# A change to a kernel

A Trainium2 kernel in raw Bass. Each change is traced through the code before it is run; then its result is given, and at the end why.

## The inputs

From the reference program:

~~~python
kernel_name = 'mk_vit_tower_cls_d1_tok_img768_r4_59e121'
~~~

The reference program's inputs, by name, type and shape:

~~~text
x: float32 [4, 3, 512, 192]
cls_tok: float32 [1, 1, 192]
L0_tok_freq_bands: float32 [6]
L0_tok_W: float32 [192, 6912]
L0_attn_norm1_w: float32 [192]
L0_attn_norm2_w: float32 [192]
L0_attn_wq: float32 [192, 512]
L0_attn_wk: float32 [192, 512]
L0_attn_wv: float32 [192, 192]
L0_attn_wo: float32 [192, 192]
L0_attn_bo: float32 [192]
L0_attn_u_param: float32 [8, 64]
L0_attn_v_param: float32 [8, 64]
L0_attn_w_pos: float32 [8, 64, 32]
L0_attn_w1: float32 [192, 384]
L0_attn_b1: float32 [384]
L0_attn_w2: float32 [384, 192]
L0_attn_b2: float32 [192]
L0_ffn_W1_w: float32 [192, 576]
L0_ffn_W1_b: float32 [576]
L0_ffn_W2_w: float32 [192, 192]
L0_ffn_W2_b: float32 [192]
L0_ffn_r_w: float32 [192, 8]
L0_ffn_r_b: float32 [8]
L0_ffn_fc_w: float32 [8, 192, 768]
L0_ffn_fc_b: float32 [8, 768]
L0_ffn_proj_w: float32 [8, 768, 192]
L0_ffn_proj_b: float32 [8, 192]
L0_ffn_ln1_w: float32 [192]
L0_ffn_ln1_b: float32 [192]
L0_ffn_ln2_w: float32 [192]
L0_ffn_ln2_b: float32 [192]
~~~

## The kernel

This version passes the check below. Parts that the changes do not touch are left out, as marked.

~~~python
from contextlib import ExitStack
import math
import numpy as np
import concourse.bass as bass
from concourse import mybir
ALU = mybir.AluOpType
ACT = mybir.ActivationFunctionType
AX = mybir.AxisListType
F32 = mybir.dt.float32
F32R = mybir.dt.float32r
BF16 = mybir.dt.bfloat16
U32 = mybir.dt.uint32
B = 4
# ... lines 14 to 34 left out
EXPERTS, TOPK, HID = 8, 2, 4 * D
HC = HID // 128
# ... lines 37 to 50 left out
def embed_phase(nc, s):
# ... lines 52 to 71 left out
    with ExitStack() as ctx:
# ... lines 73 to 102 left out
        def _(sp):
# ... lines 104 to 133 left out
            for r in range(s.RING):
                sp.dma_start(s.shear[r, 0:TILE].rearrange("r (a c) -> r a c", a=6),
                             zero[:, :].unsqueeze(1).broadcast_to([TILE, 6, s.PITCH // 6])).then_inc(zeroed, 16)
# ... lines 137 to 145 left out
        def _(pool):
# ... lines 147 to 154 left out
            for b in range(B):
                pool.wait_ge(tokens_done, b * 4 + 4)
                pool.wait_ge(kept, b * 16 + 16)
                pool.tensor_tensor(base[:, :, :], tokens[:, :, :], b2_rows[:, :].unsqueeze(1).broadcast_to([128, 4, D]), ALU.add).then_inc(base_set, 1)
        @block.vector
        def _(dve):
# ... lines 161 to 163 left out
            def shift(b, g, first):
# ... lines 165 to 173 left out
                dve.tensor_scalar(near[:, r, 0:n, :], x[:, c0:c0 + n, :], freq[:, u:u + 1], MAGIC, ALU.mult, ALU.add).then_inc(shifted, 1)
# ... lines 175 to 178 left out
            def reduce(b, g, first):
# ... lines 180 to 184 left out
                dve.scalar_tensor_tensor(out=turn[:, r, 0:n, :], in0=x[:, c0:c0 + n, :], scalar=freq[:, u:u + 1], in1=near[:, r, 0:n, :],
                                         op0=ALU.mult, op1=ALU.subtract).then_inc(turn_done, 1)
# ... lines 187 to 199 left out
            def take_sums(i):
# ... lines 201 to 204 left out
                for m in range(4):
                    dve.wait_ge(stated, i * 8 + m + 1)
                    dve.tensor_tensor(tokens[:, m, :], tokens[:, m, :], sums[m][:, D:2 * D], ALU.add).then_inc(tokens_done, 1)
# ... lines 208 to 215 left out
            def normalize(i):
# ... lines 217 to 220 left out
                for m in range(4):
                    dve.tensor_scalar(s.y[:, bass.ds(i, 1), m, :].rearrange("p b n -> p (b n)"), tokens[:, m, :], mean_var[:, m, 0:1], inv[:, 0, m:m + 1],
                                      ALU.subtract, ALU.mult).then_inc(y_ready, 1)
                dve.wait_ge(h1_flipped, i * 2 + 2)
                for m in range(4):
                    dve.tensor_scalar(h1_tok[:, m, :], tokens[:, m, :], mean_var[:, m, 0:1], inv[:, 1, m:m + 1],
                                      ALU.subtract, ALU.mult).then_inc(h1_ready, 1)
# ... lines 228 to 232 left out
            def cls_norm():
# ... lines 234 to 236 left out
                for k, row in enumerate((s.y_cls[:, :], cls_row[:, 1, :])):
                    dve.tensor_scalar(row, cls_row[:, 0, :], cls_mean_var[:, 0:1], cls_inv[:, k:k + 1],
                                      ALU.subtract, ALU.mult).then_inc(cls_rows, 1)
            def image(b, first=False, more=True):
                for g in range(NE):
# ... lines 242 to 247 left out
                    elif more:
# ... lines 249 to 252 left out
                    elif more:
# ... lines 254 to 271 left out
            for c in range(2):
                dve.tensor_scalar(s.h1T[0:DC, c, :, 0:1], cls_col[:, c:c + 1].unsqueeze(2).broadcast_to([DC, B, 1]), norm1[:, c:c + 1],
                                  None, ALU.mult).then_inc(cls_set, 1)
# ... lines 275 to 277 left out
            image(B - 1, more=False)
# ... lines 279 to 413 left out
def attention_phase(nc, s):
# ... lines 415 to 418 left out
    RT, MR, TT = 4, 5, LATE + 1
# ... lines 420 to 427 left out
    RING = s.RING
# ... lines 429 to 437 left out
    stored, bias_in = [sem(f"stored{i}") for i in range(RING)], [sem(f"bias_in{i}") for i in range(MR)]
    (total_inv, weighed, values_done, values_out, wo_done, image_done, pad_set) = (
        sem("total_inv"), sem("weighed"), sem("values_done"), sem("values_out"), sem("wo_done"), sem("image_done"),
# ... lines 441 to 453 left out
    with ExitStack() as ctx:
# ... lines 455 to 475 left out
        def _(sp):
# ... lines 477 to 482 left out
            def image(b, more):
                for g in range(NG + LAG):
                    if g < NG:
                        i0, r = TILES[g % NT]
                        x = g % RING
                        if g >= RING:
                            sp.wait_ge(bias_in[(g - RING) % MR], 16 * (b * (NG // MR) + (g - RING) // MR + 1))
# ... lines 490 to 496 left out
                    if g >= LAG:
# ... lines 498 to 505 left out
                        sp.dma_start(bias[0:r, h % MR, 0:L],
                                     row.rearrange("(r c) -> r c", r=r)[:, 0:L]).then_inc(bias_in[h % MR], 16)
                if more:
# ... lines 509 to 518 left out
        def _(pool):
# ... lines 520 to 529 left out
            def image(b, more):
                for g in range(NG):
# ... lines 532 to 534 left out
                    pool.tensor_scalar(row, row, inv[0:TILES[g % NT][1], g % TT:g % TT + 1], 1.0, ALU.mult,
                                       ALU.mult).then_inc(weighed, 1)
                    if more and EARLY_TILES.get(g - 2) in (0, 1):
# ... lines 538 to 544 left out
        def _(pe):
# ... lines 546 to 564 left out
            def image(b, more):
# ... lines 566 to 604 left out
                def flip(g):
                    i0, r = TILES[g % NT]
                    pe.wait_ge(weighed, b * NG + g + 1)
# ... lines 608 to 656 left out
                for g in range(NG):
# ... lines 658 to 665 left out
                    for w in range(2):
                        if more and g - w in EARLY_TILES:
                            early_product(EARLY_TILES[g - w], w)
                if more:
                    early_product(LAST_EARLY, 0)
                flip(NG - 3)
                if more:
# ... lines 673 to 689 left out
        def _(act):
# ... lines 691 to 713 left out
            def image(b, more):
# ... lines 715 to 743 left out
                for g in range(NG):
# ... lines 745 to 752 left out
                    if more and g - 2 in EARLY_TILES:
# ... lines 754 to 759 left out
                if more:
# ... lines 761 to 775 left out
        def _(dve):
# ... lines 777 to 816 left out
            def image(b, more):
# ... lines 818 to 824 left out
                def add_bias(g):
                    i0, r = TILES[g % NT]
                    dve.wait_ge(scores_done, b * NG + g + 1)
                    dve.wait_ge(bias_in[g % MR], 16 * (b * (NG // MR) + g // MR + 1))
# ... lines 829 to 831 left out
                    dve.tensor_tensor_reduce(halves(scores[0:r, g % TT, 0:PADL]), psum2(score_pair(g), r),
                                             halves(bias[0:r, g % MR, :]), -1.0 / 8, BIG, ALU.add, ALU.min,
# ... lines 834 to 847 left out
                for g in range(NG):
# ... lines 849 to 855 left out
                    if more and g - 2 in EARLY_TILES:
                        take(b + 1, EARLY_TILES[g - 2], 2)
                    if more and g == 29:
# ... lines 859 to 862 left out
                if more:
                    take(b + 1, LAST_EARLY, 2)
                for w in range(2):
# ... lines 866 to 868 left out
                    dve.tensor_tensor(y, pairs[0][w][:, 0:2 * D].rearrange("p (m n) -> p m n", m=2), y, ALU.add).then_inc(image_done, 1)
# ... lines 870 to 881 left out
class GlobalNorm:
# ... lines 883 to 907 left out
    def vector(self, dve):
        dve.wait_ge(self.mean_done, 1)
        dve.tensor_reduce(self.mean[:, :], self.m_ps, AX.X, ALU.add).then_inc(self.mean_out, 1)
        dve.wait_ge(self.mean_out, 1)
        dve.tensor_scalar(self.spread[:, :, :], self.means, self.mean[:, :], None, ALU.subtract).then_inc(self.spread_set, 1)
        dve.tensor_scalar(self.neg_mean[:, :], self.mean[:, :], -1.0, None, ALU.mult).then_inc(self.mean_out, 1)
        dve.wait_ge(self.spread_set, 1)
        dve.tensor_tensor(self.spread[:, :, :], self.spread[:, :, :], self.spread[:, :, :], ALU.mult).then_inc(self.spread_set, 1)
        dve.wait_ge(self.spread_set, 2)
        dve.tensor_tensor(self.spread[:, :, :], self.spread[:, :, :], self.variances, ALU.add).then_inc(self.spread_set, 1)
        dve.wait_ge(self.var_done, 1)
        dve.tensor_reduce(self.rstd[:, :], self.v_ps, AX.X, ALU.add).then_inc(self.var_out, 1)
# ... lines 920 to 922 left out
        dve.tensor_scalar(self.scale[:, :], self.weight[:, :], self.rstd[:, :], None, ALU.mult).then_inc(self.scaled, 1)
        dve.wait_ge(self.mean_out, 2)
        dve.wait_ge(self.scaled, 1)
        dve.scalar_tensor_tensor(out=self.shift[:, :], in0=self.scale[:, :], scalar=self.neg_mean[:, :], in1=self.bias[:, :],
                                 op0=ALU.mult, op1=ALU.add).then_inc(self.shifted, 1)
        dve.wait_ge(self.shifted, 1)
def tail_phase(nc, s):
# ... lines 930 to 932 left out
    squared_a, squared_d, rooted, inverted, scaled, flipped1, x_hi, x_lo = (
        sem("squared_a"), sem("squared_d"), sem("rooted"), sem("inverted"), sem("scaled"), sem("flipped1"), sem("x_hi"), sem("x_lo"))
# ... lines 935 to 938 left out
    gram_done, gram_out, keyed, keyed_out, gated, masked, exp_done, inverted_w, weighed, turned, turned_out, mixed, mixed_out = (
        sem("gram_done"), sem("gram_out"), sem("keyed"), sem("keyed_out"), sem("gated"), sem("masked"), sem("exp_done"),
        sem("inverted_w"), sem("weighed"), sem("turned"), sem("turned_out"), sem("mixed"), sem("mixed_out"))
# ... lines 942 to 955 left out
    with ExitStack() as ctx:
# ... lines 957 to 1009 left out
        def _(pool):
# ... lines 1011 to 1015 left out
            for n, (ap, value) in enumerate(consts):
                if n == 6:
                    pool.wait_ge(c_out, 1)
                    pool.wait_ge(rows_in, 32)
                    pool.tensor_tensor(s.h_cls[:, :], s.h_cls[:, :], c_y[:, :], ALU.add).then_inc(cls_based, 1)
                    pool.wait_ge(cls_based, 1)
                    pool.tensor_tensor(s.h_cls[:, :], s.h_cls[:, :], b2_rows[0:B, :], ALU.add).then_inc(cls_based, 1)
# ... lines 1023 to 1026 left out
        def _(pe):
# ... lines 1028 to 1044 left out
            def up(b, w):
                n = 2 * b + w
                pe.wait_ge(x_lo, b * 2 + 2)
                for m in range(MC):
                    if n * MC + m >= 2:
                        pe.wait_ge(gelu_done, n * MC + m - 1)
                    for t, (pw, px) in enumerate(TERMS):
                        for c in range(2):
                            mm = pe.matmul(bank[UP[(n * MC + m) % 2]][:, 0:N // 2], w1_parts[0:DC + c, pw, c, 128 * m:128 * m + 128],
                                           x[0:DC + c, b % 2, px, c, N // 2 * w:N // 2 * w + N // 2], start=t == c == 0, stop=t == 2 and c == 1)
                    mm.then_inc(up_done, 1)
# ... lines 1056 to 1064 left out
            def down(b, w):
                n = 2 * b + w
                pe.wait_ge(hidden_lo, n + 1)
                for j in range(2):
                    for m in range(MC):
                        for t, (ph, pw) in enumerate(TERMS):
                            mm = pe.matmul(bank[DOWN][:, D * j:D * j + D], hidden[:, w, ph, m, 128 * j:128 * j + 128], w2_parts[:, pw, m, :],
                                           start=m == t == 0, stop=m == MC - 1 and t == 2)
                mm.then_inc(down_done, 1)
# ... lines 1074 to 1113 left out
            def turn(b):
                for c in range(2):
                    pe.wait_ge(weighed, b * 2 + c + 1)
# ... lines 1117 to 1156 left out
            up(0, 0)
            flip1(1)
            up(0, 1)
# ... lines 1160 to 1162 left out
            down(0, 0)
            up(1, 0)
            pe.wait_ge(added_h, 1)
            down(0, 1)
            pe.wait_ge(c_gelu_done, 1)
            cls_down()
            up(1, 1)
# ... lines 1170 to 1173 left out
            down(1, 0)
# ... lines 1175 to 1181 left out
            down(1, 1)
            gates_of(0)
            up(2, 0)
            up(2, 1)
# ... lines 1186 to 1191 left out
            down(2, 0)
# ... lines 1193 to 1199 left out
            down(2, 1)
# ... lines 1201 to 1204 left out
            up(3, 0)
            up(3, 1)
# ... lines 1207 to 1211 left out
            down(3, 0)
# ... lines 1213 to 1219 left out
            down(3, 1)
# ... lines 1221 to 1260 left out
        def _(act):
# ... lines 1262 to 1266 left out
            def split_x(b):
                for c in range(2):
# ... lines 1269 to 1271 left out
                    act.activation(x[0:DC, b % 2, 0, c, :], bank[P0[c]][0:DC, :], ACT.Copy, scale=norm2[:, c:c + 1]).then_inc(x_hi, 1)
# ... lines 1273 to 1383 left out
        def _(dve):
            def square(b, into):
                for m in range(4):
                    dve.tensor_tensor_reduce(into[:, m, 0:D], s.y[:, b, m, :], s.y[:, b, m, :], 1.0, 0.0, ALU.mult, ALU.add,
# ... lines 1388 to 1392 left out
            def scale(b):
                if b:
                    dve.wait_ge(flipped1, 2 * b)
                for m in range(4):
                    dve.tensor_scalar(yn[:, m, :], s.y[:, b, m, :], inv[:, b, m:m + 1], None, ALU.mult).then_inc(scaled, 1)
            def split_x(b):
                for c in range(2):
                    dve.wait_ge(x_hi, b * 2 + c + 1)
                    dve.scalar_tensor_tensor(out=x[0:DC, b % 2, 1, c, :], in0=bank[P0[c]][0:DC, :], scalar=norm2[:, c:c + 1],
                                             in1=x[0:DC, b % 2, 0, c, :].bitcast(F32), op0=ALU.mult, op1=ALU.subtract).then_inc(x_lo, 1)
# ... lines 1403 to 1405 left out
            def add_y(b):
                dve.wait_ge(h_in[b], 16)
                dve.tensor_tensor(s.h[:, b], s.h[:, b], s.y[:, b], ALU.add).then_inc(based, 1)
            def add_h(b, w):
# ... lines 1410 to 1413 left out
                dve.tensor_tensor(h, bank[DOWN][:, 0:2 * D].rearrange("p (m n) -> p m n", m=2), h, ALU.add).then_inc(added_h, 1)
# ... lines 1415 to 1425 left out
            def make_z(b):
# ... lines 1427 to 1432 left out
                for m in range(4):
                    dve.tensor_scalar(z_tok[:, b % 2, m, 0:D], s.h[:, b, m, :], mv4[:, m, 0:1], inv4[:, m:m + 1],
                                      ALU.subtract, ALU.mult).then_inc(z_ready, 1)
# ... lines 1436 to 1438 left out
            def mask_gates(b):
# ... lines 1440 to 1442 left out
                for c in range(2):
                    dve.tensor_tensor_reduce(weights[:, c, :], bank[CHAIN][0:DC, DC * c:DC * c + DC], mask[:, :], SCALE, BIG,
                                             ALU.add, ALU.min, least[:, c:c + 1]).then_inc(masked, 1)
            def weigh(b):
                for c in range(2):
# ... lines 1448 to 1450 left out
                    dve.tensor_scalar(weights[:, c, :], weights[:, c, :], inv_w[:, c:c + 1], None, ALU.mult).then_inc(weighed, 1)
# ... lines 1452 to 1469 left out
            def add_out(b, c, pair):
                dve.wait_ge(out_done, b * 2 + c + 1)
                y = s.yT[:, c, b, :].rearrange("p (w n) -> p w n", w=2)
                dve.scalar_tensor_tensor(out=y, in0=s.psum[:, pair[0]:pair[0] + 2, 0:HALF], scalar=cb2[:, c:c + 1], in1=y,
                                         op0=ALU.add, op1=ALU.add).then_inc(added, 1)
            def statistics(b, c):
                dve.wait_ge(added, b * 2 + c + 1)
                token_statistics(dve, s, b, c, stated, aggregated)
# ... lines 1478 to 1485 left out
            dve.tensor_scalar(c_yn[:, :], c_y[:, :], c_inv[:, :], None, ALU.mult).then_inc(c_scaled, 1)
# ... lines 1487 to 1492 left out
            for c in range(2):
                dve.wait_ge(c_x_hi, 2)
                dve.scalar_tensor_tensor(out=c_x[0:DC, 1, c, :], in0=bank[CHAIN][0:DC, B * c:B * c + B], scalar=norm2[:, c:c + 1],
                                         in1=c_x[0:DC, 0, c, :].bitcast(F32), op0=ALU.mult, op1=ALU.subtract).then_inc(c_x_lo, 1)
# ... lines 1497 to 1510 left out
            dve.tensor_tensor(s.h_cls[:, :], bank[CHAIN][0:B, 0:D], s.h_cls[:, :], ALU.add).then_inc(c_added, 1)
# ... lines 1512 to 1520 left out
            dve.tensor_scalar(c_z[:, 0:D], s.h_cls[:, :], c_mv[:, 0:1], c_inv4[:, :], ALU.subtract, ALU.mult).then_inc(c_z_ready, 1)
# ... lines 1522 to 1525 left out
            for b in range(B):
                masked_row = dve.tensor_scalar(c_mask[:, b, :], c_z[:, :], s.ident[0:B, b:b + 1], None, ALU.mult)
# ... lines 1528 to 1530 left out
            dve.tensor_copy(zT[:, 0, :, 0:1], bank[CHAIN][:, 0:B].unsqueeze(2))
            dve.tensor_copy(zT[0:64, 1, :, 0:1], bank[CHAIN][0:64, B:2 * B].unsqueeze(2)).then_inc(c_z_out, 1)
# ... lines 1533 to 1565 left out
            add_out(0, 0, UP)
# ... lines 1567 to 1569 left out
            add_out(0, 1, UP)
            statistics(0, 0)
# ... lines 1572 to 1574 left out
            statistics(0, 1)
            add_out(1, 0, UP)
            take_turn(3)
            add_out(1, 1, UP)
            take_mix(3)
            statistics(1, 0)
            statistics(1, 1)
            take_flips(2, UP)
            add_out(2, 0, P0)
            add_out(2, 1, P1)
            take_flips(3, UP)
            statistics(2, 0)
            statistics(2, 1)
            add_out(3, 0, P0)
            statistics(3, 0)
            add_out(3, 1, P1)
            statistics(3, 1)
            dve.wait_ge(aggregated, 2 * B)
def experts_phase(nc, s):
# ... lines 1594 to 1598 left out
        sem("averaged"), sem("differed"), sem("exp_sum"), sem("set_done"), sem("normed_a"), sem("normed_d"))
    fc_in, proj_in = [[sem(f"fc_in{k}{part}") for part in range(2)] for k in range(TOPK)], [sem(f"proj_in{k}") for k in range(TOPK)]
    fb_first_in, fb_in, bias_in, weighed, based = sem("fb_first_in"), sem("fb_in"), sem("bias_in"), sem("weighed"), sem("based")
    x_hi, x_lo, w_hi, w_lo = sem("x_hi"), sem("x_lo"), sem("w_hi"), sem("w_lo")
    up_done, gelu_done, hidden_hi, hidden_lo, down_done, added = (
        sem("up_done"), sem("gelu_done"), sem("hidden_hi"), sem("hidden_lo"), sem("down_done"), sem("added"))
    stated, aggregated = sem("stated"), sem("aggregated")
    GB = 3
    WIDE = HALF + 1
    PASSES, ITEMS = B * TOPK, B * TOPK * HC
    HALVES = (slice(0, HID // 2), slice(HID // 2, HID))
    TERMS = ((0, 0), (0, 1), (1, 0))
    UP, OUT = ((0, 1), (2, 3)), ((4, 5), (6, 7))
    with ExitStack() as ctx:
        sb = lambda n, sh, dt=F32: ctx.enter_context(nc.sbuf_tensor(f"e_{n}", sh, dt))
        norm = GlobalNorm(nc, s, ctx, "g1", s.ln1_w, s.ln1_b)
        ones = sb("ones", [1, 128])
        mean = sb("mean", [128, 2, B])
        score, top = sb("score", [1, B, EXPERTS]), sb("top", [1, B, 8])
        index = sb("index", [1, B * 8], U32)
        both_exps, total, inv = sb("both_exps", [1, 2, B, 8]), sb("total", [1, B]), sb("inv", [1, B])
        gates = sb("gates", [128, B, 8])
        fc, proj = sb("fc", [128, TOPK, 2, HID]), sb("proj", [128, TOPK, HC, D])
        fc_parts, fc_stack = sb("fc_parts", [128, TOPK, 2, HID], F32R), sb("fc_stack", [128, TOPK, HID], F32R)
        proj_parts, proj_stack = sb("proj_parts", [128, TOPK, 2, HC, 128], F32R), sb("proj_stack", [128, TOPK, HC, 128], F32R)
        fb, pb = sb("fb", [128, B, TOPK, HC]), sb("pb", [128, B, TOPK, 2])
        x = sb("x", [128, 2, 2, 2, PADL + 2], F32R)
        whole = sb("whole", [128, GB, PADL])
        hidden = sb("hidden", [128, 2, HC, PADL + 2], F32R)
        psum2 = lambda pair: s.psum[:, pair[0]:pair[0] + 2, 0:HALF]
        halves = lambda ap: ap.rearrange("p (w n) -> p w n", w=2)
        block = ctx.enter_context(nc.Block(no_gpsimd_drain=True))
        split = lambda n: (n // HC // TOPK, n // HC % TOPK, n % HC)
        @block.sync
        def _(sp):
            def expert(b, k):
                return sp.value_load(index[0:1, b * 8 + k:b * 8 + k + 1], min_val=0, max_val=EXPERTS - 1)
            def load(p):
                b, k = divmod(p, TOPK)
                e = expert(b, k)
                if p >= TOPK:
                    sp.wait_ge(w_lo, 3 * (p - TOPK + 1))
                for part, cols in enumerate(HALVES):
                    sp.dma_start(fc[:, k, :, cols], s.d["e_fc"][bass.ds(e, 1), :, :, cols].rearrange("e p c n -> (e p) c n")).then_inc(fc_in[k][part], 16)
                if b == 0:
                    sp.dma_start(fb[:, b, k], s.d["e_fcb"][bass.ds(e, 1)].rearrange("e p c -> (e p) c")).then_inc(fb_first_in, 16)
                sp.dma_start(proj[:, k], s.d["e_proj"][bass.ds(e, 1)].rearrange("e p c n -> (e p) c n")).then_inc(proj_in[k], 16)
            sp.wait_ge(indexed, 1)
            for k in range(TOPK):
                load(k)
            sp.wait_ge(indexed, B)
            for b in range(B):
                for k in range(TOPK):
                    e = expert(b, k)
                    sp.dma_start(pb[:, b, k], s.d["e_pb"][bass.ds(e, 1)].rearrange("e p c -> (e p) c")).then_inc(bias_in, 16)
                    if b:
                        sp.dma_start(fb[:, b, k], s.d["e_fcb"][bass.ds(e, 1)].rearrange("e p c -> (e p) c")).then_inc(fb_in, 16)
            for p in range(TOPK, PASSES):
                load(p)
        @block.gpsimd
        def _(pool):
            pool.memset(x[:, :, :, :, PADL:PADL + 2].bitcast(F32), 0.0).then_inc(set_done, 1)
            pool.wait_ge(set_done, 1)
            pool.memset(hidden[:, :, :, PADL:PADL + 2].bitcast(F32), 0.0).then_inc(set_done, 1)
            pool.wait_ge(set_done, 2)
            pool.memset(ones[:, :], 1.0).then_inc(set_done, 1)
            pool.wait_ge(set_done, 3)
        @block.tensor
        def _(pe):
            norm.tensor(pe)
            pe.wait_ge(averaged, 2)
            for b in range(B):
                for c, (_, n) in enumerate(BLOCKS):
                    mm = pe.matmul(s.bank[2][0:1, EXPERTS * b:EXPERTS * b + EXPERTS], mean[0:n, c, b:b + 1], s.e_rw[0:n, c, :],
                                   start=c == 0, stop=c == 1)
            mm.then_inc(scores_done, 1)
            pe.wait_ge(set_done, 3)
            pe.wait_ge(gated, 1)
            pe.matmul(s.bank[3][:, 0:8 * B], ones[:, :], both_exps[:, 1, :, :].rearrange("p b n -> p (b n)"), start=True, stop=True).then_inc(spread, 1)
            pe.wait_ge(spread_out, 1)
            def up(n):
                b, k, m = split(n)
                if n % (TOPK * HC) == 0:
                    pe.wait_ge(x_lo, b + 1)
                if m in (0, HC // 2):
                    pe.wait_ge(w_lo, 3 * (n // HC) + 1 + m // (HC // 2))
                if n >= 2:
                    pe.wait_ge(gelu_done, n - 1)
                cols = slice(128 * m, 128 * m + 128)
                for w in range(2):
                    out, tokens = s.bank[UP[n % 2][w]][:, 0:WIDE], slice(w * HALF, w * HALF + WIDE)
                    for t, (pw, px) in enumerate(TERMS):
                        pe.matmul(out, fc_parts[:, k, pw, cols], x[:, b % 2, px, 0, tokens], start=t == 0, stop=False)
                    for px in range(2):
                        mm = pe.matmul(out, fc_stack[:, k, cols], x[:, b % 2, px, 1, tokens], start=False, stop=px == 1)
                mm.then_inc(up_done, 1)
            def down(n):
                b, k, m = split(n)
                if m == 0:
                    pe.wait_ge(w_lo, 3 * (n // HC) + 3)
                    if n:
                        pe.wait_ge(added, 3 * (n // HC))
                pe.wait_ge(hidden_lo, n + 1)
                for w in range(2):
                    tokens = slice(w * HALF, w * HALF + WIDE)
                    for t, (pw, ph) in enumerate(TERMS):
                        pe.matmul(s.bank[OUT[0][w]][:, 0:WIDE], proj_parts[:, k, pw, m, :], hidden[:, ph, m, tokens],
                                  start=m == t == 0, stop=m == HC - 1 and t == 2)
                    for ph in range(2):
# ... lines 1708 to 1731 stand in the diff
                act.activation(s.yT[:, 0, b, :], s.yT[:, 0, b, :], ACT.Identity, bias=norm.shift[:, 0:1],
                               scale=norm.scale[:, 0:1]).then_inc(normed_a, 1)
            def split_image(b):
                if b >= 2:
                    act.wait_ge(up_done, (b - 1) * TOPK * HC)
                act.copy(x[:, b % 2, 0, 0, 0:PADL], s.yT[:, 0, b, :]).then_inc(x_hi, 1)
                for rows in (slice(0, 64), slice(64, 128)):
                    act.copy(x[rows, b % 2, 0, 1, 0:PADL], s.yT[0:64, 1, b, :]).then_inc(x_hi, 1)
            def split_fc(p, part):
                k, cols = p % TOPK, HALVES[part]
                act.wait_ge(fc_in[k][part], 16 * (p // TOPK + 1))
                if p >= TOPK:
                    act.wait_ge(up_done, (p - TOPK + 1) * HC)
                act.copy(fc_parts[:, k, 0, cols], fc[:, k, 0, cols])
                act.copy(fc_stack[:, k, cols], fc[:, k, 1, cols]).then_inc(w_hi, 1)
            def split_proj(p):
                k = p % TOPK
                act.wait_ge(proj_in[k], 16 * (p // TOPK + 1))
                if p >= TOPK:
                    act.wait_ge(down_done, (p - TOPK + 1) * HC)
                act.copy(proj_parts[:, k, 0], proj[:, k, :, 0:128])
                act.copy(proj_stack[:, k, :, 0:64], proj[:, k, :, 128:D]).then_inc(w_hi, 1)
            def item(n):
                b, k, m = split(n)
                act.wait_ge(up_done, n + 1)
                if n >= GB:
                    act.wait_ge(hidden_lo, n - GB + 1)
                act.activation(halves(whole[:, n % GB, :]), psum2(UP[n % 2]), ACT.Gelu_apprx_tanh,
                               bias=fb[:, b, k, m:m + 1]).then_inc(gelu_done, 1)
                act.wait_ge(gelu_done, n + 1)
                if n >= HC:
                    act.wait_ge(down_done, n - HC + 1)
                act.copy(hidden[:, 0, m, 0:PADL], whole[:, n % GB, :]).then_inc(hidden_hi, 1)
            norm.scalar(act)
            act.wait_ge(norm.shifted, 1)
            normalize(0)
            act.wait_ge(normed_a, 1)
            act.wait_ge(normed_d, 1)
            act.wait_ge(set_done, 2)
            split_image(0)
            act.wait_ge(differed, 2)
            act.activation(both_exps[:, :, :, :], both_exps[:, :, :, :], ACT.Exp).then_inc(exp_done, 1)
            for b in range(1, B):
                normalize(b)
            act.wait_ge(normed_a, B)
            act.wait_ge(normed_d, B)
# ... lines 1778 to 1804 stand in the diff
                dve.tensor_scalar(s.yT[0:64, 1, b, :], s.yT[0:64, 1, b, :], norm.scale[0:64, 1:2], norm.shift[0:64, 1:2],
                                  ALU.mult, ALU.add).then_inc(normed_d, 1)
            def split_image(b):
                dve.wait_ge(x_hi, 3 * b + 1)
                dve.tensor_tensor(x[:, b % 2, 1, 0, 0:PADL], s.yT[:, 0, b, :], x[:, b % 2, 0, 0, 0:PADL].bitcast(F32), ALU.subtract)
                dve.wait_ge(x_hi, 3 * b + 2)
                for rows in (slice(0, 64), slice(64, 128)):
                    low = dve.tensor_tensor(x[rows, b % 2, 1, 1, 0:PADL], s.yT[0:64, 1, b, :], x[0:64, b % 2, 0, 1, 0:PADL].bitcast(F32), ALU.subtract)
                dve.wait_ge(x_hi, 3 * b + 3)
                low.then_inc(x_lo, 1)
            def split_fc(p, part):
                k, cols = p % TOPK, HALVES[part]
                dve.wait_ge(w_hi, 3 * p + part + 1)
                dve.tensor_tensor(fc_parts[:, k, 1, cols], fc[:, k, 0, cols], fc_parts[:, k, 0, cols].bitcast(F32), ALU.subtract)
                low = fc_stack[64:128, k, cols]
                dve.tensor_tensor(low, fc[64:128, k, 1, cols], low.bitcast(F32), ALU.subtract).then_inc(w_lo, 1)
            def split_proj(p):
                k = p % TOPK
                dve.wait_ge(w_hi, 3 * p + 3)
                dve.tensor_tensor(proj_parts[:, k, 1], proj[:, k, :, 0:128], proj_parts[:, k, 0].bitcast(F32), ALU.subtract)
                dve.tensor_tensor(proj_stack[:, k, :, 64:128], proj[:, k, :, 128:D], proj_stack[:, k, :, 0:64].bitcast(F32),
                                  ALU.subtract).then_inc(w_lo, 1)
            def add_biases(b):
                dve.wait_ge(x_lo, b + 1)
                for c, (_, n) in enumerate(BLOCKS):
                    y = s.yT[0:n, c, b, :]
                    dve.tensor_scalar(y, y, pb[0:n, b, 0, c:c + 1], None, ALU.add).then_inc(based, 1)
            def item(n):
                m = n % HC
                dve.wait_ge(hidden_hi, n + 1)
                dve.tensor_tensor(hidden[:, 1, m, 0:PADL], whole[:, n % GB, :], hidden[:, 0, m, 0:PADL].bitcast(F32), ALU.subtract).then_inc(hidden_lo, 1)
            def add_out(p):
                b, k = divmod(p, TOPK)
                dve.wait_ge(based, 2 * b + 2)
                dve.wait_ge(down_done, (p + 1) * HC)
                for i, (c, rows) in enumerate(((0, slice(0, 128)), (1, slice(0, 64)), (1, slice(64, 128)))):
                    n = BLOCKS[c][1]
                    y = halves(s.yT[0:n, c, b, :])
                    if i == 2 or k:
                        dve.wait_ge(added, 3 * p + (2 if i == 2 else 0))
                    dve.scalar_tensor_tensor(out=y, in0=s.psum[rows, OUT[c][0]:OUT[c][0] + 2, 0:HALF], scalar=gates[0:n, b, k:k + 1], in1=y,
                                             op0=ALU.mult, op1=ALU.add).then_inc(added, 1)
            def statistics(b, c):
                dve.wait_ge(added, TOPK * 3 * b + 3 * (TOPK - 1) + 1 + 2 * c)
                token_statistics(dve, s, b, c, stated, aggregated)
            norm.vector(dve)
            for c in range(2):
                dve.tensor_scalar(mean[:, c, :], norm.means[:, c, :], norm.scale[:, c:c + 1], norm.shift[:, c:c + 1],
                                  ALU.mult, ALU.add).then_inc(averaged, 1)
            normalize(0)
            dve.wait_ge(scores_done, 1)
            dve.tensor_tensor(score[:, :, :], s.bank[2][0:1, 0:B * EXPERTS].rearrange("p (b n) -> p b n", b=B),
                              s.e_rb[:, :].unsqueeze(1).broadcast_to([1, B, EXPERTS]), ALU.add).then_inc(scores_out, 1)
            dve.wait_ge(scores_out, 1)
            for b in range(B):
                dve.max(top[:, b, :], score[:, b, :]).then_inc(ranked, 1)
                dve.wait_ge(ranked, b + 1)
                dve.max_index(index[:, 8 * b:8 * b + 8], top[:, b, :], score[:, b, :]).then_inc(indexed, 1)
            for i, values in enumerate((score, top)):
                dve.tensor_tensor(both_exps[:, i, :, :], values[:, :, :], top[:, :, 0:1].broadcast_to([1, B, 8]), ALU.subtract).then_inc(differed, 1)
            split_image(0)
            for b in range(1, B):
                normalize(b)
            dve.wait_ge(exp_done, 1)
            dve.tensor_reduce(total[:, :], both_exps[:, 0, :, :], AX.X, ALU.add).then_inc(exp_sum, 1)
            dve.wait_ge(exp_sum, 1)
            dve.reciprocal(inv[:, :], total[:, :]).then_inc(inverted, 1)
            dve.wait_ge(inverted, 1)
            dve.tensor_tensor(both_exps[:, 1, :, :], both_exps[:, 1, :, :], inv[:, :].unsqueeze(2).broadcast_to([1, B, 8]), ALU.mult).then_inc(gated, 1)
            dve.wait_ge(spread, 1)
            dve.tensor_copy(gates[:, :, :], s.bank[3][:, 0:8 * B].rearrange("p (b n) -> p b n", b=B)).then_inc(spread_out, 1)
            dve.wait_ge(spread_out, 1)
            dve.wait_ge(normed_a, B)
# ... lines 1878 to 1920 stand in the diff
    normed_a, normed_d, flipped, cls_flipped, summed, cls_summed, stored = (
        sem("normed_a"), sem("normed_d"), sem("flipped"), sem("cls_flipped"), sem("summed"), sem("cls_summed"), sem("stored"))
    BANKS, BANK0, CLS = 5, 3, 2
    with ExitStack() as ctx:
        norm = GlobalNorm(nc, s, ctx, "g2", s.ln2_w, s.ln2_b)
        block = ctx.enter_context(nc.Block(no_gpsimd_drain=True))
        where = [(b, w) for b in range(B) for w in range(2)]
        @block.vector
        def _(dve):
            norm.vector(dve)
            def normalize(b):
                dve.tensor_scalar(s.yT[0:64, 1, b, :], s.yT[0:64, 1, b, :], norm.scale[0:64, 1:2], norm.shift[0:64, 1:2],
                                  ALU.mult, ALU.add).then_inc(normed_d, 1)
            normalize(0)
            for n, (b, w) in enumerate(where):
                if w == 0 and b + 1 < B:
                    normalize(b + 1)
                dve.wait_ge(flipped, n + 1)
                h = s.h[:, b, 2 * w:2 * w + 2, :]
                dve.tensor_tensor(h, s.bank[BANK0 + n % BANKS][:, 0:2 * D].rearrange("p (m n) -> p m n", m=2), h, ALU.add).then_inc(summed, 1)
            dve.wait_ge(cls_flipped, 1)
            dve.tensor_tensor(s.h_cls[:, :], s.bank[CLS][0:B, 0:D], s.h_cls[:, :], ALU.add).then_inc(cls_summed, 1)
        @block.tensor
        def _(pe):
            norm.tensor(pe)
            for n, (b, w) in enumerate(where):
                pe.wait_ge(normed_a, b + 1)
                pe.wait_ge(normed_d, b + 1)
                if n >= BANKS:
                    pe.wait_ge(summed, n - BANKS + 1)
                for i in range(2):
                    i0 = 1 + 256 * w + 128 * i
                    for c, (c0, rows) in enumerate(BLOCKS):
                        mm = pe.transpose(s.bank[BANK0 + n % BANKS][:, D * i + c0:D * i + c0 + rows], s.yT[0:rows, c, b, i0:i0 + 128], s.ident[0:rows, 0:rows])
                mm.then_inc(flipped, 1)
            for c, (c0, rows) in enumerate(BLOCKS):
                mm = pe.transpose(s.bank[CLS][0:B, c0:c0 + rows], s.yT[0:rows, c, :, 0:1].rearrange("p b n -> p (b n)"), s.ident[0:rows, 0:rows])
            mm.then_inc(cls_flipped, 1)
        @block.scalar
        def _(act):
            norm.scalar(act)
            act.wait_ge(norm.shifted, 1)
            for b in range(B):
                act.activation(s.yT[:, 0, b, :], s.yT[:, 0, b, :], ACT.Identity, bias=norm.shift[:, 0:1],
                               scale=norm.scale[:, 0:1]).then_inc(normed_a, 1)
        @block.sync
        def _(sp):
            for n, (b, w) in enumerate(where):
                sp.wait_ge(summed, n + 1)
                i0 = 1 + 256 * w
                sp.dma_start(s.out[b, i0:i0 + 256, :].rearrange("(m p) d -> p m d", p=128), s.h[:, b, 2 * w:2 * w + 2, :]).then_inc(stored, 16)
            sp.wait_ge(cls_summed, 1)
            sp.dma_start(s.out[:, 0, :], s.h_cls[:, :]).then_inc(stored, 16)
            sp.wait_ge(stored, 16 * (2 * B + 1))
def carve(flat):
    taken = [0]
    def room(rows, *shape):
        start = taken[0]
        taken[0] += math.prod(shape)
        part = flat[0:rows, start:taken[0]]
        return part.rearrange("p (a b) -> p a b", a=shape[0]) if len(shape) == 2 else part
    return room
def program(nc, d):
    with ExitStack() as ctx:
        s = Shared()
        s.d, s.out = d, d["out"]
        sb = lambda n, sh, dt=F32: ctx.enter_context(nc.sbuf_tensor(n, sh, dt))
        in_use = []
        def semaphore(name):
            in_use.append(nc.alloc_semaphore(name=name))
            return in_use[-1]
        def free_semaphores():
            nc.clear_and_free_semaphores(in_use)
            in_use.clear()
            nc.all_engine_barrier()
        s.sem = semaphore
        s.psum = ctx.enter_context(nc.psum_tensor("psum", [128, 8, 512], F32))
        s.bank = [s.psum[:, i, :] for i in range(8)]
        s.ident = sb("ident", [128, 128])
        s.RING, s.PITCH = 20, 2 * L
# ... lines 2001 to 2035 left out
def layouts(i):
# ... lines 2037 to 2110 left out
    a["e_fcb"] = np.asarray(i["L0_ffn_fc_b"]).reshape(EXPERTS, HC, 128).transpose(0, 2, 1)
    a["e_proj"] = np.asarray(i["L0_ffn_proj_w"]).reshape(EXPERTS, HC, 128, D).transpose(0, 2, 1, 3)
# ... lines 2113 to 2127 left out
~~~

## The check

Each version is built for the chip and then run in the instruction-level simulator with its race detector on. The run must end, and the outputs must be finite and agree with the reference within bounds. A version can fail by a data race, a semaphore race, a deadlock, NaN or inf, wrong values, a read of memory that it has not written, or a refusal by the build. The simulator fills memory that was never written with NaN and refuses most reads of bytes that still belong to an earlier tile. The race detector takes semaphore waits and drains, with what follows from them, as order. Queue order serves between TensorE's matmuls and transposes, except in the row-tile case below; on another engine it does not order a compute instruction's write after an earlier compute instruction's read, whatever the distance. It also counts as data races, when nothing orders them, two engines on one PSUM bank and 32-partition quadrant, reads included; two matmuls from different row tiles of one tiling mode into one bank and quadrant; and two Pool instructions in which different Q7 cores both read or both write the same 16 partitions, the cores being counted from each operand's start partition. A wait on an engine's compute instruction covers its earlier compute instructions. Most reads of SBUF or PSUM bytes last written under another tensor's name are refused, padding included.

## Change 1, to the kernel above

~~~diff
--- before.py
+++ after.py
@@ -1708,24 +1708,11 @@
                         mm = pe.matmul(s.bank[OUT[1][w]][:, 0:WIDE], proj_stack[:, k, m, :], hidden[:, ph, m, tokens],
                                        start=m == ph == 0, stop=m == HC - 1 and ph == 1)
                 mm.then_inc(down_done, 1)
-            up(0)
-            up(1)
             for p in range(PASSES):
-                n = p * HC
-                up(n + 2)
-                up(n + 3)
-                down(n)
-                up(n + 4)
-                down(n + 1)
-                up(n + 5)
-                down(n + 2)
-                down(n + 3)
-                if p + 1 < PASSES:
-                    up(n + 6)
-                down(n + 4)
-                if p + 1 < PASSES:
-                    up(n + 7)
-                down(n + 5)
+                for m in range(HC):
+                    up(p * HC + m)
+                for m in range(HC):
+                    down(p * HC + m)
         @block.scalar
         def _(act):
             def normalize(b):
@@ -1778,27 +1765,19 @@
             split_fc(0, 0)
             split_fc(0, 1)
             act.wait_ge(fb_first_in, 16 * TOPK)
-            item(0)
-            split_proj(0)
-            item(1)
-            split_fc(1, 0)
-            item(2)
-            split_fc(1, 1)
-            item(3)
-            item(4)
-            split_proj(1)
-            item(5)
-            act.wait_ge(fb_in, 16 * (B - 1) * TOPK)
-            for p in range(1, PASSES):
-                more = p + 1 < PASSES
+            for p in range(PASSES):
                 for m in range(HC):
                     item(p * HC + m)
-                    if more and m < 2:
-                        split_fc(p + 1, m)
-                    if more and m == 2 and p % TOPK == TOPK - 1:
+                    if p == m == 0:
+                        split_proj(0)
+                if p == 0:
+                    act.wait_ge(fb_in, 16 * (B - 1) * TOPK)
+                if p + 1 < PASSES:
+                    split_fc(p + 1, 0)
+                    split_fc(p + 1, 1)
+                    split_proj(p + 1)
+                    if p % TOPK == TOPK - 1:
                         split_image(p // TOPK + 1)
-                    if more and m == 3:
-                        split_proj(p + 1)
         @block.vector
         def _(dve):
             def normalize(b):
@@ -1878,43 +1857,31 @@
             dve.wait_ge(normed_d, B)
             split_fc(0, 0)
             split_fc(0, 1)
-            item(0)
-            split_proj(0)
-            item(1)
-            dve.wait_ge(bias_in, 16 * B * TOPK)
-            dve.tensor_tensor(pb[:, :, :, :], pb[:, :, :, :],
-                              gates[:, :, 0:TOPK].unsqueeze(3).broadcast_to([128, B, TOPK, 2]), ALU.mult).then_inc(weighed, 1)
-            dve.wait_ge(weighed, 1)
-            dve.tensor_tensor(pb[:, :, 0, :], pb[:, :, 0, :], pb[:, :, 1, :], ALU.add).then_inc(weighed, 1)
-            dve.wait_ge(weighed, 2)
-            split_fc(1, 0)
-            item(2)
-            split_fc(1, 1)
-            item(3)
-            add_biases(0)
-            item(4)
-            split_proj(1)
-            item(5)
-            for p in range(1, PASSES):
+            for p in range(PASSES):
                 b, k = divmod(p, TOPK)
-                more = p + 1 < PASSES
                 for m in range(HC):
                     item(p * HC + m)
-                    if more and m < 2:
-                        split_fc(p + 1, m)
-                    if m == 1:
-                        add_out(p - 1)
-                    if m in (2, 3) and k == 0:
-                        statistics(b - 1, m - 2)
-                    if more and m == 2 and k == TOPK - 1:
+                    if p == m == 0:
+                        split_proj(0)
+                if p == 0:
+                    dve.wait_ge(bias_in, 16 * B * TOPK)
+                    dve.tensor_tensor(pb[:, :, :, :], pb[:, :, :, :],
+                                      gates[:, :, 0:TOPK].unsqueeze(3).broadcast_to([128, B, TOPK, 2]), ALU.mult).then_inc(weighed, 1)
+                    dve.wait_ge(weighed, 1)
+                    dve.tensor_tensor(pb[:, :, 0, :], pb[:, :, 0, :], pb[:, :, 1, :], ALU.add).then_inc(weighed, 1)
+                    dve.wait_ge(weighed, 2)
+                    add_biases(0)
+                if p + 1 < PASSES:
+                    split_fc(p + 1, 0)
+                    split_fc(p + 1, 1)
+                    split_proj(p + 1)
+                    if k == TOPK - 1:
                         split_image(b + 1)
-                    if more and m == 3:
-                        split_proj(p + 1)
-                    if more and m == 4 and k == TOPK - 1:
                         add_biases(b + 1)
-            add_out(PASSES - 1)
-            statistics(B - 1, 0)
-            statistics(B - 1, 1)
+                add_out(p)
+                if k == TOPK - 1:
+                    statistics(b, 0)
+                    statistics(b, 1)
             dve.wait_ge(aggregated, 2 * B)
 def output_phase(nc, s):
     sem = lambda n: s.sem(f"o_{n}")
~~~

### Trace

1. The hunks, in order.
- PE: the interleaved `up`/`down` order becomes six `up`, then six `down` per pass. Touches UP and OUT banks, `x`, `fc_parts`, `proj_parts`, `hidden`, and `up_done`/`down_done`.
- Act: items 0..5 run first (with `split_proj(0)` after item 0), then `split_fc(p+1,0/1)`, `split_proj(p+1)`, and on odd p `split_image`. Formerly these sat between items (for p >= 1 after m = 0, 1, 2, 3).
- DVE: the same regrouping. The `pb` weighting, `add_biases(0)`, `add_out(p)` and `statistics` move to the end of each pass.
The old calls n..n+5 and the slicing give HC = 6, with TOPK = 2, B = 4, PASSES = 8, GB = 3.

2. Can PE stall at pass 0? `up(0)` waits `x_lo` 1 and `w_lo` 1; `up(2)` waits `gelu_done` 1, and so on to `up(5)` with `gelu_done` 4. Act item n waits `up_done` n+1. Item 3 waits `hidden_lo` 1, supplied by DVE item(0), which comes before `split_proj(0)` on DVE. That one waits `w_hi` 3, and Act raises it after item 0 with no PE wait. `up(3)` waits `w_lo` 2, which precedes the items. `down(0)` waits `w_lo` 3 and `hidden_lo` 1. No cycle exists here.

3. Pass 0 to pass 1. DVE ends pass 0 with `split_fc(1,*)` (`w_hi` 4, 5), `split_proj(1)` (`w_hi` 6), then `add_out(0)`, which waits `down_done` 6. PE's down(0..5) needs `hidden_lo` 1..6, already given. Act item 6 waits `up_done` 7 and `down_done` 1. PE `down(6)` waits `added` 3, which `add_out(0)` gives before DVE item(6). That closes.

4. Pass 1 tail and loads. `load(2)` on SP waits `w_lo` 3 and `load(3)` waits 6. Act `split_fc(2,0)` waits `fc_in[0][0]` 32 and `up_done` 6; `split_proj(2)` waits `down_done` 6. All are reached. Counts of `w_hi`/`w_lo` stay in order, three per pass: fc0, fc1, proj. The last pass p = 7 skips the splits, and `add_out(7)` waits `down_done` 48, which is the total. No deadlock.

5. PSUM. `up(n)` overwrites UP[n%2] after `gelu_done` n-1, which is the gelu of item n-2, the reader of that pair. The OUT pairs are read by `add_out(p)` after all of down(p), and `down(6(p+1))` waits `added` 3(p+1). The up and down banks differ (0..3 and 4..7). These accesses are ordered.

6. `whole` and `hidden`. Gelu n overwrites slot n%3 after `hidden_lo` n-2, whose DVE subtraction waited for `hidden_hi` n-2, so both readers are finished. Act writes `hidden[:, 0, m]` for n >= 6 after `down_done` n-5, meaning down(n-6) is done; DVE's low half follows through `hidden_hi`.

7. `yT`. `add_biases(b)` waits `x_lo` b+1 and stands after DVE's `wait_ge(x_hi, 3 * b + 3)`, so Act's reads of `yT` are over. `add_out(1)` comes after `add_biases(1)`, with `based` 4 available and only 2 needed. `added` 3p orders k = 1 after k = 0. The statistics waits for b = 0 are 4 and 6, both reached by `add_out(1)`.

8. `x` for a new image. Who orders Act's three copies before PE's read? Act's `split_image(1)` writes `x[:,1,0,0]` (`x_hi` 4), `x[0:64,1,0,1]` (`x_hi` 5) and `x[64:128,1,0,1]` (`x_hi` 6). DVE `split_image(1)` waits 4, subtracts, waits 5, then issues the two low subtractions, both of which read only `x[0:64, ..., 0, 1, ...]`. Only then comes the wait for 6, followed by `low.then_inc(x_lo, 1)`. The increment attaches to the `low` instruction, which stands ahead of that wait; the Trainium skill's PSUM page says an engine-attached update fires on completion of its instruction. So `x_lo` 2 proves `x_hi` 5, not 6.

9. Does another wait of PE cover the third copy? `up(12)` has m = 0, b = 1. Its waits are `x_lo` 2, `w_lo` 3*2+1 = 7 and `gelu_done` 11.
- `w_lo` 7 comes from DVE `split_fc(2,0)`, issued before `split_image(1)`; it rests on Act's `w_hi` 7, also before Act's `split_image(1)`.
- `gelu_done` 11 is the gelu of item 10. Act now runs items 6..11, then the splits, then `split_image(1)`, so item 10 precedes the copy.
- Earlier PE waits in down(6..11) are `w_lo` 6, `added` 3 and `hidden_lo` up to 12, all older than the copy.
None reaches the copy that raises `x_hi` 6.

10. Was it covered before? In the old order Act ran `split_image(1)` after item(8) (m = 2), and `up(12)` waited `gelu_done` 11, item 10's gelu, later on Act's queue. A wait on an engine's compute instruction covers its earlier compute instructions, so the old schedule closed it. For image 0, `up(0)` waits `w_lo` 1 from DVE `split_fc(0,0)`, which stands after DVE's wait for `x_hi` 3; still closed.

11. Consequence: `up(12)` runs `pe.matmul(out, fc_stack[:, k, cols], x[:, b % 2, px, 1, tokens], ...)` over all 128 rows with px = 0, reading `x[64:128,1,0,1,:]` while Act may still be writing it. `up(13)` waits `gelu_done` 12, item 11, also before the copy; only `up(14)` with 13 is later. The pattern returns at `up(24)` and `up(36)`. If the read really came first, image 1's rows would be unwritten, but the missing order itself is present whatever the timing.

12. Overwriting `x` for b = 2 waits `up_done` 12, so that direction holds. `pb` and `fb` keep their `bias_in` and `fb_in` waits. Operands are unchanged, so no legality issue arises.

13. Weighing: no deadlock and no illegal operand was found. One access pair lost its order: Act's third copy in `split_image(b)` for b >= 1 against PE's first two `up` of that image. The detector works from waits, so the forecast is a data race on SBUF `x`.

Verdict before the run: it fails with a data race (chance of passing: 8 in 100).

### Result

The version failed with a data race.

~~~text
RaceCondition: Single-core race (core 0)
READ(e_x) without proper synchronization with prior op WRITE(e_x) which is Activation instruction #909, but this READ is only synchronized with Activation instructions through #908.
Prior Instruction I-10448 : ACT TensorCopy out=[dt.float32r@e_x_set+266772:[[4128, 64], [1, 514]]] in=[dt.float32@yT_set+2570:[[4112, 64], [1, 514]]]  update:S[e_x_hi]++1
Current Instruction I-9518 :  PE Matmult out=[dt.float32@psum_set:[[4096, 128], [1, 258]]] in=[dt.float32r@e_x_set+2580:[[4128, 128], [1, 258]], dt.float32r@e_fc_stack_set:[[1536, 128], [1, 128]]] start_tensor_calc=False stop_tensor_calc=False tile_size=(128, 128) tile_position=(0, 0) 
~~~

## Trying a fix

Steps 8 to 11 found this fault. Activation #909, I-10448, is the third copy of `split_image(1)`, partitions 64 to 127; PE's I-9518 is ordered only through #908. A repair must put `x_hi` 3b+3 before the instruction that raises `x_lo`, which serves every image.

~~~diff
--- before.py
+++ after.py
@@ -1787,8 +1787,7 @@
                 dve.wait_ge(x_hi, 3 * b + 1)
                 dve.tensor_tensor(x[:, b % 2, 1, 0, 0:PADL], s.yT[:, 0, b, :], x[:, b % 2, 0, 0, 0:PADL].bitcast(F32), ALU.subtract)
-                dve.wait_ge(x_hi, 3 * b + 2)
+                dve.wait_ge(x_hi, 3 * b + 3)
                 for rows in (slice(0, 64), slice(64, 128)):
                     low = dve.tensor_tensor(x[rows, b % 2, 1, 1, 0:PADL], s.yT[0:64, 1, b, :], x[0:64, b % 2, 0, 1, 0:PADL].bitcast(F32), ALU.subtract)
-                dve.wait_ge(x_hi, 3 * b + 3)
                 low.then_inc(x_lo, 1)
             def split_fc(p, part):
~~~

Both low subtractions now follow all three Act copies, so `x_lo` b+1 carries that order to PE for every image. The earlier wait adds no cycle: Act issues the three copies in a row, with no wait between them. Counts and space stay the same. What remains is a second fault hidden behind the first, perhaps in `token_statistics`, whose body is left out; the regrouped counts were traced and hold, so that risk is small. Chance of passing: 92 in 100.

The patched version passed the check.

The pass confirms that DVE's earlier wait for `x_hi` 3b+3 restores the lost order and hides no second fault in the simulator; the patched version was not run on a chip. It cures the fault and keeps the regrouping. It gives up the overlap of both low subtractions with Act's third copy. The word "must" before the patch was too strict: a wait of PE itself for `x_hi` 3b+3 before the first `up` of image b would also give the order.

## Why change 1 failed

The deciding rule is the Trainium skill's, on its PSUM page: an engine-attached update fires when its own instruction completes, so a wait printed after that instruction adds nothing to it. Before change 1, PE's wait for the gelu of item 10, later on Act's queue, covered the copy.

On a chip the engines are likewise ordered only by semaphores, so PE may read unwritten or old rows. The documented durations suggest that the copy usually finishes during the two subtractions, but that is luck of timing; not run.

The trace in hindsight. The forecast before the run was right, by the real cause. Steps 8 and 9 decided it, and both hold. Step 10 correctly names the old cover by item 10, and for image 0 the cover by DVE's `split_fc(0, 0)`. The message settles the pair and the px = 0 operand of step 11. It does not show images 2 and 3 separately, but the patched line serves every image, and the patched version passed. Recounted: `added` 4 and 6, `up_done` 12, `w_lo` 6 and 7 all hold. Step 1 inferred HC = 6 from the old call list, and the message's `fc_stack` row of 1536 = 2*768 confirms it, with HID = 6*128.

To carry over. When regrouping moves a producer's copies later on its queue, recheck every consumer that was covered only by a wait on that queue's later work. Of the waits on an engine's queue, a semaphore increment proves only those issued before the instruction it is attached to, not one printed between that instruction and its `then_inc`.
